# A change to a kernel

A Trainium2 kernel in raw Bass. Each change is traced through the code before it is run; then its result is given, and at the end why.

## The inputs

From the reference program:

~~~python
kernel_name = 'mk_perceiver_d2_seqx_r4_3bd6bf'
~~~

The reference program's inputs, by name, type and shape:

~~~text
x: float32 [1, 128, 256]
ctx_1024: float32 [1, 12544, 256]
mask_BxS2_bk0: bool [1, 12544]
L0_xattn_Wq: float32 [256, 1024]
L0_xattn_Wkv: float32 [256, 2048]
L0_xattn_Wo: float32 [1024, 256]
L0_xattn_bo: float32 [256]
L0_attn_alpha: float32 []
L0_attn_Wq: float32 [256, 256]
L0_attn_bq: float32 [256]
L0_attn_Wk: float32 [256, 256]
L0_attn_bk: float32 [256]
L0_attn_Wv: float32 [256, 256]
L0_attn_bv: float32 [256]
L0_attn_W_o: float32 [16, 16, 16]
L0_attn_Wfc: float32 [256, 256]
L0_attn_bfc: float32 [256]
L0_ffn_Wg: float32 [256, 8]
L0_ffn_bg: float32 [8]
L0_ffn_W1: float32 [8, 256, 512]
L0_ffn_b1: float32 [8, 512]
L0_ffn_W2: float32 [8, 512, 256]
L0_ffn_b2: float32 [8, 256]
L1_xattn_W: float32 [256, 256]
L1_xattn_b: float32 [256]
L1_attn_W_xproj: float32 [256, 96]
L1_attn_W_dt: float32 [64, 256]
L1_attn_b_dt: float32 [256]
L1_attn_A_log: float32 [256, 16]
L1_attn_D: float32 [256]
L1_ffn_gate_w: float32 [32, 256]
L1_ffn_gate_bias: float32 [32]
L1_ffn_expert_gate: float32 [32, 128, 256]
L1_ffn_expert_up: float32 [32, 128, 256]
L1_ffn_expert_down: float32 [32, 256, 128]
L1_ffn_shared_gate: float32 [256, 256]
L1_ffn_shared_up: float32 [256, 256]
L1_ffn_shared_down: float32 [256, 256]
~~~

## The kernel

This version passes the check below. Parts that the changes do not touch are left out, as marked.

~~~python
from contextlib import ExitStack
import concourse.bass as bass
from concourse import mybir
F32 = mybir.dt.float32
F32R = mybir.dt.float32r
BF16 = mybir.dt.bfloat16
I32 = mybir.dt.int32
U8 = mybir.dt.uint8
ALU = mybir.AluOpType
ACT = mybir.ActivationFunctionType
AX_X = mybir.AxisListType.X
P = 128
# ... lines 13 to 16 left out
NT = 7
CK = NT * P
HK = CK // 2
H0, DH0 = 16, 64
# ... lines 21 to 28 left out
def build(nc, t, out):
    with ExitStack() as top:
        def sb(name, shape, dt=F32, ctx=top):
            return ctx.enter_context(nc.sbuf_tensor(name, shape, dt))
        ps = top.enter_context(nc.psum_tensor("ps", [P, 8, 512], F32))
        named = {}
        def sem(name):
            if name not in named:
                named[name] = top.enter_context(nc.semaphore(name))
            return named[name]
# ... lines 39 to 70 left out
        def norm_vector(dve, n):
# ... lines 72 to 77 left out
            nc.vector.tensor_scalar(xn[:, :], res[:, :], mv[:, 0:1], rstd[:, 0:1], ALU.subtract,
# ... lines 79 to 131 left out
def stage_context(nc, t, sb, sem, link, ps, norms, v):
# ... lines 133 to 135 left out
    steps = H0 * chunks
# ... lines 137 to 140 left out
    W = H0 * DH0
    WG = HG * DH0
    PAIRS = H0 // 2
    V_AT = (0, 1, 2, 3, 4, 5, 7)
    v_steps = [u for u in range(steps - HG) if u % HG in V_AT]
    with ExitStack() as keep:
        U = sb("U", [P, H0, P], F32, keep)
        den = sb("den", [P, H0], F32, keep)
        rden = sb("rden", [P, H0], F32, keep)
# ... lines 150 to 158 left out
        pT = [sb(f"pT{i}", [P, NT, 2, P], F32R, keep) for i in range(2)]
        osb = sb("osb", [P, P], F32, keep)
        nm = sb("nm", [P, 2, H0], F32, keep)
# ... lines 162 to 177 left out
        S = [ps[:, 2 * i:2 * i + 2, 0:HK] for i in range(2)]
        turned = ps[:, 4:6, :].rearrange("p b n -> p (b n)")
        pT_ps = turned[:, 0:CK].rearrange("p (t q) -> p t q", q=P)
# ... lines 181 to 196 left out
        with nc.Block() as block:
            @block.sync
            def _(sp):
# ... lines 200 to 217 left out
                sp.wait_ge(sem("pv_done"), steps - HG)
# ... lines 219 to 221 left out
            def _(pool):
                def split_context(c):
                    b = c % 2
                    pool.wait_ge(sem("rawT_in"), 16 * (c + 1))
                    if c >= 2:
                        pool.wait_ge(sem("piece_done"), H0 * (c - 1))
                    nc.gpsimd.tensor_copy(cTh[b][:, :, :], raw[:, :, :]).then_inc(sem("cT_split"), 1)
                    pool.wait_ge(sem("cT_split"), 2 * c + 1)
                    nc.gpsimd.tensor_tensor(cTl[b][:, :, :], raw[:, :, :], cTh[b][:, :, :].bitcast(F32),
                                            ALU.subtract).then_inc(sem("cT_split"), 1)
                def split_value_weight(part, n):
                    pool.wait_ge(sem("wv_in"), 16 * n)
                    link(pool, nc.gpsimd.tensor_copy(wvh[:, :, part], wv[:, :, part]), "pool_chain")
                    nc.gpsimd.tensor_tensor(wvl[:, :, part], wv[:, :, part], wvh[:, :, part].bitcast(F32),
                                            ALU.subtract).then_inc(sem("wv_split"), 1)
                def split_values(j):
                    g, i = j // NT + 1, j % NT
                    pool.wait_ge(sem("vraw_ready"), j + 1)
                    if g == 1:
                        pool.wait_ge(sem("q_done"), 1)
                        pool.wait_ge(sem("wk_split"), 4)
                    else:
                        pool.wait_ge(sem("pv_done"), HG * (g - 1))
                    link(pool, nc.gpsimd.tensor_copy(v_high(g, i), by_head(Vraw[:, j % 2, :])), "pool_chain")
                    nc.gpsimd.tensor_tensor(v_low(g, i), by_head(Vraw[:, j % 2, :]), v_high(g, i).bitcast(F32),
                                            ALU.subtract).then_inc(sem("v_split"), 1)
                link(pool, nc.gpsimd.memset(v["zero"][:, :], 0.0), "pool_chain")
                link(pool, nc.gpsimd.memset(v["ident"][:, :], 0.0), "pool_chain")
                nc.gpsimd.affine_select(out=v["ident"][:, :], in_=v["ident"][:, :], compare_op=ALU.not_equal,
                                        fill=1.0, base=0, pattern=[[1, P]],
                                        channel_multiplier=-1).then_inc(sem("ident_ready"), 1)
                link(pool, nc.gpsimd.memset(v["minus_half"][:, :], -0.5), "pool_chain")
                norm_pool(pool, 0)
                split_context(0)
                split_value_weight(left, 1)
                split_value_weight(right, 2)
                split_context(1)
                link(pool, nc.gpsimd.memset(v["ones"][:, :], 1.0), "pool_chain")
                link(pool, nc.gpsimd.memset(v["row0"][:, :], 0.0), "pool_chain")
                nc.gpsimd.memset(v["row0"][0:1, :], 1.0)
                link(pool, nc.gpsimd.memset(v["hmask"][:, :], 1.0), "pool_chain")
                link(pool, nc.gpsimd.affine_select(out=v["hmask"][:, :], in_=v["hmask"][:, :], compare_op=ALU.is_ge,
                                                   fill=0.0, base=0, pattern=[[-DH1, HPT]],
                                                   channel_multiplier=1), "pool_chain")
                nc.gpsimd.affine_select(out=v["hmask"][:, :], in_=v["hmask"][:, :], compare_op=ALU.is_ge,
                                        fill=0.0, base=DH1 - 1, pattern=[[DH1, HPT]], channel_multiplier=-1)
                nc.gpsimd.affine_select(out=v["tri"][:, :], in_=v["ones"][:, :], compare_op=ALU.is_ge,
                                        fill=0.0, base=0, pattern=[[1, P]], channel_multiplier=-1)
                link(pool, nc.gpsimd.memset(v["below"][:, :, :], 1.0), "pool_chain")
                nc.gpsimd.affine_select(out=v["below"][:, :, :], in_=v["below"][:, :, :], compare_op=ALU.is_gt,
                                        fill=0.0, base=0, pattern=[[1, E1], [-1, E1]], channel_multiplier=0)
                nc.gpsimd.iota(v["disti"][:, 0, :], pattern=[[2, P]], base=0, channel_multiplier=-2)
                nc.gpsimd.iota(v["disti"][:, 1, :], pattern=[[-2, P]], base=0,
                               channel_multiplier=2).then_inc(sem("consts_ready"), 1)
                for u in range(steps - HG):
                    if u in v_steps:
                        split_values(v_steps.index(u))
                    elif u % H0 == H0 - 2 and u // H0 + 2 < chunks:
                        split_context(u // H0 + 2)
            @block.scalar
            def _(act):
                act.wait_ge(sem("q_done"), 1)
                nc.scalar.activation(qh[:, :, :], q_ps(ps), ACT.Copy, scale=SCALE).then_inc(sem("qh_ready"), 1)
                def high_parts(p):
                    act.wait_ge(sem("piece_done"), p + 1)
                    if p // 2 >= RING:
                        act.wait_ge(sem("scores_done"), p // 2 - RING + 1)
                    slot, cols = piece_of(p)
                    nc.scalar.copy(Kh[:, slot, cols], ps[:, piece_bank(p), 0:HK]).then_inc(sem("kh_ready"), 1)
                def exp_step(u):
                    par, h, b = (u // H0) % 2, u % H0, u % 8
                    act.wait_ge(sem("max_done"), u + 1)
                    if u >= 8:
                        act.wait_ge(sem("u_added"), u - 7)
                    nc.scalar.activation(al[:, b:b + 1], nm[:, 1 - par, h:h + 1], ACT.Exp,
                                         bias=nm[:, par, h:h + 1], scale=-1.0)
                    nc.scalar.activation(prob[:, :, :], S[u % 2], ACT.Exp, bias=nm[:, par, h:h + 1],
                                         scale=1.0, accum_out=rs[:, b:b + 1]).then_inc(sem("exp_done"), 1)
                for p in range(AHEAD):
                    high_parts(p)
                for i in range(NT):
                    act.wait_ge(sem("v_done"), i + 1)
                    nc.scalar.copy(v_high(0, i), by_head(ps[:, first_bank(i), :])).then_inc(sem("first_vh"), 1)
                    if i == 2:
                        exp_step(0)
# ... lines 307 to 320 stand in the diff
                        act.wait_ge(sem("heads_turned"), 1)
                        nc.scalar.copy(oT[:, 0:4, :].rearrange("p m q -> p (m q)"), ps[:, 7, :]).then_inc(sem("oT_ready"), 1)
                act.wait_ge(sem("heads_turned"), 2)
                nc.scalar.copy(oT[:, 4:7, :].rearrange("p m q -> p (m q)"), ps[:, 7, 0:3 * P]).then_inc(sem("oT_ready"), 1)
                act.wait_ge(sem("heads_turned"), 3)
                nc.scalar.copy(oT[:, 7, :], ps[:, 4, 0:P]).then_inc(sem("oT_ready"), 1)
            @block.vector
            def _(dve):
                nc.vector.memset(U[:, :, :].rearrange("p h c -> p (h c)"), 0.0)
                nc.vector.memset(den[:, :], 0.0)
                link(dve, nc.vector.memset(nm[:, :, :].rearrange("p a h -> p (a h)"), BIG), "post_chain")
                dve.wait_ge(sem("x_in"), 16)
                norm_vector(dve, 0)
                def split_key_weight(part, n):
                    dve.wait_ge(sem("wk_in"), 16 * n)
                    nc.vector.tensor_copy(wkh[:, :, part], wk[:, :, part]).then_inc(sem("wk_split"), 1)
                    dve.wait_ge(sem("wk_split"), 2 * n - 1)
                    nc.vector.tensor_tensor(wkl[:, :, part], wk[:, :, part], wkh[:, :, part].bitcast(F32),
                                            ALU.subtract).then_inc(sem("wk_split"), 1)
                def low_parts(p):
                    dve.wait_ge(sem("kh_ready"), p + 1)
                    slot, cols = piece_of(p)
                    nc.vector.tensor_tensor(Kl[:, slot, cols], ps[:, piece_bank(p), 0:HK], Kh[:, slot, cols].bitcast(F32),
                                            ALU.subtract).then_inc(sem("kl_ready"), 1)
                def max_step(u):
                    par, h = (u // H0) % 2, u % H0
                    dve.wait_ge(sem("max_done"), u)
                    dve.wait_ge(sem("scores_done"), u // 2 + 1)
                    nc.vector.tensor_reduce(nmx[:, :], S[u % 2], mybir.AxisListType.XY, ALU.max,
                                            negate=True).then_inc(sem("chunk_max"), 1)
                    dve.wait_ge(sem("chunk_max"), u + 1)
                    nc.vector.tensor_scalar(nm[:, par, h:h + 1], nmx[:, :], nm[:, 1 - par, h:h + 1], None,
                                            ALU.min).then_inc(sem("max_done"), 1)
                def add_parts(u):
                    dve.wait_ge(sem("pv_done"), u + 1)
                    nc.vector.tensor_reduce(osb[:, :], OT_ps.rearrange("p (a q) -> p q a", a=2), AX_X,
                                            ALU.add).then_inc(sem("o_added"), 1)
                def update_sums(u):
                    h, b = u % H0, u % 8
                    dve.wait_ge(sem("p_turned"), u + 3)
                    nc.vector.scalar_tensor_tensor(U[:, h, :], U[:, h, :], al[:, b:b + 1], O_ps,
                                                   ALU.mult, ALU.add).then_inc(sem("u_added"), 1)
                def scale_sums(m):
                    h = 2 * m
                    dve.wait_ge(sem("u_added"), steps - H0 + h + 2)
                    nc.vector.reciprocal(rden[:, h:h + 2], den[:, h:h + 2])
                    link(dve, nc.vector.tensor_tensor(U[:, h:h + 2, 0:DH0], U[:, h:h + 2, 0:DH0], U[:, h:h + 2, DH0:P],
                                                      ALU.add), "post_chain")
                    nc.vector.tensor_tensor(U[:, h, :].rearrange("p (s c) -> p s c", s=2), U[:, h:h + 2, 0:DH0],
                                            rden[:, h:h + 2].unsqueeze(2).broadcast_to([P, 2, DH0]),
                                            ALU.mult).then_inc(sem("U_scaled"), 1)
                split_key_weight(left, 1)
                dve.wait_ge(sem("qh_ready"), 1)
                nc.vector.scalar_tensor_tensor(ql[:, :, :], q_ps(ps), SCALE, qh[:, :, :].bitcast(F32), ALU.mult,
                                               ALU.subtract).then_inc(sem("ql_ready"), 1)
                split_key_weight(right, 2)
                for p in range(AHEAD):
                    low_parts(p)
                for i in range(NT):
                    dve.wait_ge(sem("first_vh"), i + 1)
                    nc.vector.tensor_tensor(v_low(0, i), by_head(ps[:, first_bank(i), :]), v_high(0, i).bitcast(F32),
                                            ALU.subtract).then_inc(sem("first_vl"), 1)
                    if i == 1:
                        max_step(0)
                max_step(1)
                for u in range(steps):
# ... lines 387 to 403 stand in the diff
                        add_parts(u - 1)
                    if u >= steps - H0 + 3 and u % 2 == 1:
                        scale_sums((u - (steps - H0) - 3) // 2)
                update_sums(steps - 2)
                add_parts(steps - 1)
                update_sums(steps - 1)
                scale_sums(PAIRS - 1)
                dve.wait_ge(sem("y0_done"), 1)
                nc.vector.tensor_tensor(res[:, :], res[:, :], ps[:, 0, 0:D], ALU.add).then_inc(sem("res_ready"), 1)
            @block.tensor
            def _(pe):
                pe.wait_ge(sem("ident_ready"), 1)
                norm_tensor(pe, 0)
                pe.wait_ge(sem("wq_in"), 16)
                for m in range(PAIRS):
                    for k in range(KT):
                        mm = nc.tensor.matmul(ps[:, m // 4, (m % 4) * P:(m % 4 + 1) * P], wq[:, k, m * P:(m + 1) * P],
                                              xnT[:, k, :], start=(k == 0), stop=(k == KT - 1))
                mm.then_inc(sem("q_done"), 1)
                def piece(p):
                    c, m, half, n = p // H0, (p % H0) // 2, p % 2, 0
                    for w, x in ((wkh, cTh[c % 2]), (wkl, cTh[c % 2]), (wkh, cTl[c % 2])):
                        if p == 0 and n == KT:
                            pe.wait_ge(sem("wk_split"), 2)
                        if p % H0 == 0 and n == 2 * KT:
                            pe.wait_ge(sem("cT_split"), 2 * c + 2)
                        for k in range(KT):
                            mm = nc.tensor.matmul(ps[:, piece_bank(p), 0:HK], w[:, k, m * P:(m + 1) * P],
                                                  x[:, k, half * HK:(half + 1) * HK],
                                                  start=(n == 0), stop=(n == 3 * KT - 1))
                            n += 1
                    mm.then_inc(sem("piece_done"), 1)
                def values(g, i, bank):
                    c, n = g // 2, 0
                    cols = (left, right)[g % 2]
                    for x, w in ((cTh[c % 2], wvh), (cTl[c % 2], wvh), (cTh[c % 2], wvl)):
                        for k in range(KT):
                            mm = nc.tensor.matmul(ps[:, bank, :], x[:, k, i * P:(i + 1) * P], w[:, k, cols],
                                                  start=(n == 0), stop=(n == 3 * KT - 1))
                            n += 1
                    mm.then_inc(sem("v_done"), 1)
                def scores(pair):
                    m, slot = pair % PAIRS, pair % RING
                    for half in range(2):
                        keys, n = slice(half * HK, (half + 1) * HK), 0
                        for w, x in ((qh, Kh), (qh, Kl), (ql, Kh)):
                            for s in range(2):
                                mm = nc.tensor.matmul(S[s][:, half, :], w[halves[s], m, :], x[halves[s], slot, keys],
                                                      start=(n == 0), stop=(n == 2))
                            n += 1
                    mm.then_inc(sem("scores_done"), 1)
                def turn_sums(u):
                    pe.wait_ge(sem("o_added"), u + 1)
                    return nc.tensor.transpose(O_ps, osb[:, :], ident[:, :])
                def weighted_sum(u):
                    h, g = u % H0, u // HG
                    pe.wait_ge(sem("pTl_ready"), u + 1)
                    if u >= 1:
                        pe.wait_ge(sem("o_added"), u)
                    if h % HG == 0:
                        if g == 0:
                            pe.wait_ge(sem("first_vl"), NT)
                        else:
                            pe.wait_ge(sem("v_split"), NT * g)
                    for k in range(NT):
                        mm = nc.tensor.matmul(OT_ps, V[g % 2][:, k, h % HG, :],
                                              pT[u % 2][:, k, :, :].rearrange("p a q -> p (a q)"),
                                              start=(k == 0), stop=(k == NT - 1))
                    mm.then_inc(sem("pv_done"), 1)
                def turn_heads(pairs, bank):
                    pe.wait_ge(sem("U_scaled"), pairs[-1] + 1)
                    for i, m in enumerate(pairs):
                        mm = nc.tensor.transpose(ps[:, bank, i * P:(i + 1) * P], U[:, 2 * m, :], ident[:, :])
                    mm.then_inc(sem("heads_turned"), 1)
                def project(pairs):
                    for m in pairs:
                        mm = nc.tensor.matmul(ps[:, 0, 0:D], oT[:, m, :], wo[:, m, :], start=False,
                                              stop=(m == PAIRS - 1))
                    return mm
                pe.wait_ge(sem("cT_split"), 1)
                pe.wait_ge(sem("wk_split"), 1)
                piece(0)
                piece(1)
                piece(2)
                piece(3)
                pe.wait_ge(sem("ql_ready"), 1)
                pe.wait_ge(sem("kl_ready"), 2)
                scores(0)
                pe.wait_ge(sem("wv_split"), 1)
                for i in range(NT):
                    if i < 3:
                        pe.wait_ge(sem("kl_ready"), i + 2)
                    else:
                        pe.wait_ge(sem("first_vl"), i - 1)
                    values(0, i, first_bank(i))
                pe.wait_ge(sem("kl_ready"), AHEAD)
                pe.wait_ge(sem("first_vl"), 1)
                pe.wait_ge(sem("wk_split"), 4)
                pe.wait_ge(sem("wv_split"), 2)
# ... lines 503 to 508 stand in the diff
                        pe.wait_ge(sem("u_added"), u - 2)
                    for k in range(NT):
                        mm = nc.tensor.transpose(pT_ps[:, k, :],
                                                 prob[:, :, :].rearrange("p a n -> p (a n)")[:, k * P:(k + 1) * P],
                                                 ident[:, :])
# ... lines 514 to 522 stand in the diff
                        if j == 0:
                            pe.wait_ge(sem("first_vl"), NT)
                        else:
                            pe.wait_ge(sem("vraw_ready"), j)
                        if u >= 2:
                            pe.wait_ge(sem("o_added"), u - 1)
                        if gn % 2 == 0 and i == 0:
                            pe.wait_ge(sem("cT_split"), gn + 2)
                        values(gn, i, 6)
                    p = u + AHEAD
                    if p < steps:
                        if p == AHEAD:
                            pe.wait_ge(sem("first_vl"), NT)
                        pe.wait_ge(sem("kl_ready"), p)
                        piece(p)
                    if u >= 1:
                        if u in v_steps:
                            pe.wait_ge(sem("vraw_ready"), v_steps.index(u) + 1)
                        weighted_sum(u - 1)
                    if u == steps - 1:
                        pe.wait_ge(sem("consts_ready"), 1)
                        pe.wait_ge(sem("post_in"), 32)
                        nc.tensor.matmul(ps[:, 0, 0:D], ones[0:1, :], v["brow"][0:1, 0:D], start=True, stop=False)
                        pe.wait_ge(sem("oT_ready"), 1)
                        project(range(0, 4))
                    if u == steps - 3:
                        pe.wait_ge(sem("kl_ready"), steps)
                        turn_heads((0, 1, 2, 3), 7)
                pe.wait_ge(sem("u_added"), steps - 2)
                turn_sums(steps - 2).then_inc(sem("p_turned"), 1)
                weighted_sum(steps - 1)
                turn_heads((4, 5, 6), 7)
                pe.wait_ge(sem("u_added"), steps - 1)
                turn_sums(steps - 1).then_inc(sem("p_turned"), 1)
                pe.wait_ge(sem("oT_ready"), 2)
                project(range(4, 7))
                turn_heads((7,), 4)
                pe.wait_ge(sem("oT_ready"), 3)
                project((7,)).then_inc(sem("y0_done"), 1)
def stage_mix1(nc, t, sb, sem, link, ps, norms, v):
    norm_vector, norm_pool, norm_tensor = norms
    res, xnT = v["res"], v["xnT"]
    wg, wu, wd, below = v["wg"], v["wu"], v["wd"], v["below"]
    FACTOR = 2.5
    EB = 4
    blocks = [range(e, min(e + EB, EA)) for e in range(0, EA, EB)]
    with ExitStack() as own:
        sc = sb("f_sc", [P, E1], F32, own)
        ch = sb("f_ch", [P, E1], F32, own)
        best = sb("f_best", [P, GR, 8], F32, own)
        gs = sb("f_gs", [P, GR], F32, own)
        gsel = sb("f_gsel", [P, GR], F32, own)
        grank = sb("f_grank", [P, GR], F32, own)
        gw = sb("f_gw", [P, GR, GR], F32, own)
        gt = sb("f_gt", [P, GR, GR], F32, own)
        top = sb("f_top", [P, TE], F32, own)
        over = sb("f_over", [P, E1], F32, own)
        same = sb("f_same", [P, E1], F32, own)
        PAD = E1 // 2
        run = [sb(f"f_run{i}", [P, PAD + E1], F32, own) for i in range(2)]
        sel = sb("f_sel", [P, E1], F32, own)
        one = sb("f_one", [P, 2], F32, own)
        comb = sb("f_comb", [P, EA], F32, own)
        gate = [sb(f"f_gate{i}", [P, EB * F1], F32, own) for i in range(2)]
        act_ = [sb(f"f_act{i}", [P, EB, P], F32, own) for i in range(2)]
        acc = [res[:, :], sb("f_acc", [P, D], F32, own)[:, :]]
        def y_of(n, j):
            return ps[:, 4 + 2 * (n % 2) + j // 2, (j % 2) * D:(j % 2 + 1) * D]
        with nc.Block() as block:
            @block.vector
            def _(dve):
                for i in range(2):
                    nc.vector.memset(run[i][:, 0:PAD], 0.0)
                norm_vector(dve, 5)
                def gated(n):
                    b, w = n % 2, len(blocks[n]) * P
                    dve.wait_ge(sem("gate_ready"), n + 1)
                    if n >= 2:
                        dve.wait_ge(sem("y5_part"), EB // 2 * (n - 1))
                    nc.vector.tensor_tensor(act_[b][:, :, :].rearrange("p e q -> p (e q)")[:, 0:w], gate[b][:, 0:w],
# ... lines 603 to 704 left out
def stage_scan(nc, t, sb, sem, link, ps, norms, v):
# ... lines 706 to 711 left out
    with ExitStack() as own:
# ... lines 713 to 736 left out
        with nc.Block() as block:
# ... lines 738 to 780 left out
            def _(dve):
# ... lines 782 to 790 left out
                steps = 0
                def halved(op):
                    nonlocal steps
                    for cols in (slice(0, D // 2), slice(D // 2, D)):
                        if steps >= 2:
                            dve.wait_ge(sem("softplus_steps"), steps - 1)
                        op(cols).then_inc(sem("softplus_steps"), 1)
                        steps += 1
# ... lines 799 to 807 left out
                dve.wait_ge(sem("softplus_steps"), steps)
# ... lines 809 to 888 left out
def stage_relu_context(nc, t, sb, sem, link, ps, norms, v):
# ... lines 890 to 893 left out
    with ExitStack() as own:
# ... lines 895 to 917 left out
        S = ps[:, 2:4, 0:HK]
# ... lines 919 to 927 left out
        with nc.Block() as block:
# ... lines 929 to 940 left out
            def _(pool):
                norm_pool(pool, 3)
                def split_low(b):
                    nc.gpsimd.tensor_tensor(cTl[:, :, :], raw[b][:, :, :], cTh[:, :, :].bitcast(F32),
                                            ALU.subtract).then_inc(sem("dcTl_ready"), 1)
                def keys_low(g):
                    nc.gpsimd.tensor_tensor(part(kTl, g), part(kT, g), part(kTh, g).bitcast(F32),
                                            ALU.subtract).then_inc(sem("dkTl_ready"), 1)
# ... lines 949 to 967 left out
            def _(act):
# ... lines 969 to 984 left out
                def exp_step(b):
                    nc.scalar.activation(al[:, b:b + 1], nm[:, 1 - b:2 - b], ACT.Exp, bias=nm[:, b:b + 1], scale=-1.0)
                    nc.scalar.activation(prob[:, :, :], S, ACT.Exp, bias=nm[:, b:b + 1], scale=1.0,
                                         accum_out=rs[:, b:b + 1]).then_inc(sem("dexp_done"), 1)
# ... lines 989 to 997 left out
                exp_step(0)
                def round_of(i, end):
                    for b in range(2):
# ... lines 1001 to 1013 left out
                        if more:
# ... lines 1015 to 1019 left out
                            exp_step(1 - b)
# ... lines 1021 to 1024 left out
            def _(dve):
# ... lines 1026 to 1032 left out
                nc.vector.tensor_tensor(ql[:, :, :], qT[:, :, :], qh[:, :, :].bitcast(F32),
                                        ALU.subtract).then_inc(sem("dq_split"), 1)
# ... lines 1035 to 1038 left out
                def rows_low(b, n):
                    hi = kNh[b][:, tiles_of(n), :].rearrange("p a d -> p (a d)").bitcast(F32)
                    nc.vector.tensor_tensor(kNl[b][:, tiles_of(n), :].rearrange("p a d -> p (a d)"),
                                            ps[:, KB[n], 0:hi.shape[1]], hi, ALU.subtract).then_inc(sem("dkNl_ready"), 1)
# ... lines 1043 to 1058 left out
                def round_of(i, end):
                    for b in range(2):
# ... lines 1061 to 1068 left out
                        for n, tiles in enumerate(PG):
                            dve.wait_ge(sem("dpTh_ready"), i * 4 + (2 * b + n + 1))
                            cols = slice(tiles[0] * P, (tiles[-1] + 1) * P)
                            nc.vector.tensor_tensor(pTl[:, cols], ps[:, 4 + n, 0:len(tiles) * P],
                                                    pTh[:, cols].bitcast(F32), ALU.subtract).then_inc(sem("dpTl_ready"), 1)
# ... lines 1074 to 1098 left out
            def _(pe):
# ... lines 1100 to 1114 left out
                def scores(b, low_parts):
                    halves = [slice(half * HK, (half + 1) * HK) for half in range(2)]
                    for half, cols in enumerate(halves):
                        nc.tensor.matmul(S[:, half, :], one_b[:, :], mneg[b][:, cols], start=True, stop=False)
                    for n, (q, c) in enumerate(((qh, kTh), (ql, kTh), (qh, kTl))):
                        if n == 2:
                            pe.wait_ge(sem("dkTl_ready"), low_parts)
                        for half, cols in enumerate(halves):
                            for k in range(KT):
                                mm = nc.tensor.matmul(S[:, half, :], q[:, k, :], c[:, k, cols], start=False,
                                                      stop=(n == 2 and k == KT - 1))
                    mm.then_inc(sem("ds_done"), 1)
# ... lines 1127 to 1149 left out
                scores(0, KG)
                def round_of(i, end):
                    for b in range(2):
# ... lines 1153 to 1167 left out
                        if more:
# ... lines 1169 to 1173 left out
                            scores(1 - b, i * (2 * KG) + KG * (b + 2))
# ... lines 1175 to 1202 left out
def stage_mix0(nc, t, sb, sem, link, ps, norms, v):
# ... lines 1204 to 1207 left out
    with ExitStack() as own:
# ... lines 1209 to 1219 left out
        with nc.Block() as block:
            @block.gpsimd
            def _(pool):
# ... lines 1223 to 1226 left out
                nc.gpsimd.tensor_tensor(v["d_wxl"][:, :, :], v["wx"][:, :, :], v["d_wxh"][:, :, :].bitcast(F32),
                                        ALU.subtract).then_inc(sem("wx_split"), 1)
# ... lines 1229 to 1231 left out
                nc.gpsimd.tensor_tensor(v["d_cTl"][:, :, :], v["d_raw0"][:, :, :], v["d_cTh"][:, :, :].bitcast(F32),
                                        ALU.subtract).then_inc(sem("dcTl_ready"), 1)
# ... lines 1234 to 1325 left out
def stage_band(nc, t, sb, sem, link, ps, norms, v):
# ... lines 1327 to 1330 left out
    with ExitStack() as own:
# ... lines 1332 to 1354 left out
        with nc.Block() as block:
# ... lines 1356 to 1374 left out
            def _(pool):
                norm_pool(pool, 1)
                pool.wait_ge(sem("s1_max"), 1)
                nc.gpsimd.tensor_tensor(part(s, 0), part(s, 0), heads(mx, 0).unsqueeze(2).broadcast_to([P, HPT, P]),
                                        ALU.subtract).then_inc(sem("s1_shifted0"), 1)
            @block.vector
            def _(dve):
# ... lines 1382 to 1385 left out
                link(dve, nc.vector.tensor_tensor(diff[:, :], xnT[:, :, P - 1], xnT[:, :, P - 2], ALU.subtract), "band_chain")
# ... lines 1387 to 1419 left out
                nc.vector.tensor_tensor(part(s, 1), part(s, 1), heads(mx, 1).unsqueeze(2).broadcast_to([P, HPT, P]),
                                        ALU.subtract).then_inc(sem("s1_shifted"), 1)
# ... lines 1422 to 1508 left out
def layout(inputs):
# ... lines 1510 to 1519 left out
    t = {
# ... lines 1521 to 1523 left out
        "wk0": rows(a["L0_xattn_Wkv"][:, :H0 * DH0]),
        "wv0": rows(a["L0_xattn_Wkv"][:, H0 * DH0:]),
# ... lines 1526 to 1559 left out
~~~

## The check

Each version is built for the chip and then run in the instruction-level simulator with its race detector on. The run must end, and the outputs must be finite and agree with the reference within bounds. A version can fail by a data race, a semaphore race, a deadlock, NaN or inf, wrong values, a read of memory that it has not written, or a refusal by the build. The simulator fills memory that was never written with NaN and refuses most reads of bytes that still belong to an earlier tile.

## Change 1, to the kernel above

~~~diff
--- before.py
+++ after.py
@@ -307,14 +307,14 @@
                 for u in range(steps):
                     act.wait_ge(sem("p_turned"), u + 1)
                     nc.scalar.activation(pT[u % 2][:, :, 0, :], pT_ps, ACT.Copy).then_inc(sem("pTh_ready"), 1)
+                    if u + 1 < steps:
+                        exp_step(u + 1)
                     if u in v_steps:
                         j = v_steps.index(u)
                         act.wait_ge(sem("v_done"), NT + j + 1)
                         if j >= 2:
                             act.wait_ge(sem("v_split"), j - 1)
                         nc.scalar.copy(Vraw[:, j % 2, :], ps[:, 6, :]).then_inc(sem("vraw_ready"), 1)
-                    if u + 1 < steps:
-                        exp_step(u + 1)
                     if u + AHEAD < steps:
                         high_parts(u + AHEAD)
                     if u == steps - 2:
@@ -387,17 +387,16 @@
                     h, b = u % H0, u % 8
                     if 1 <= u and u - 1 + AHEAD < steps:
                         low_parts(u - 1 + AHEAD)
-                    dve.wait_ge(sem("pTh_ready"), u + 1)
-                    nc.vector.tensor_tensor(pT[u % 2][:, :, 1, :], pT_ps, pT[u % 2][:, :, 0, :].bitcast(F32),
-                                            ALU.subtract).then_inc(sem("pTl_ready"), 1)
                     if u % 2 == 1 and u + 1 < steps:
                         max_step(u + 1)
                     if u >= 2:
                         update_sums(u - 2)
-                    if u >= H0:
-                        dve.wait_ge(sem("u_added"), u - H0 + 1)
+                    dve.wait_ge(sem("exp_done"), u + 1)
                     nc.vector.tensor_scalar(den[:, h:h + 1], den[:, h:h + 1], al[:, b:b + 1],
                                             rs[:, b:b + 1], ALU.mult, ALU.add)
+                    dve.wait_ge(sem("pTh_ready"), u + 1)
+                    nc.vector.tensor_tensor(pT[u % 2][:, :, 1, :], pT_ps, pT[u % 2][:, :, 0, :].bitcast(F32),
+                                            ALU.subtract).then_inc(sem("pTl_ready"), 1)
                     if u % 2 == 1 and u + 2 < steps:
                         max_step(u + 2)
                     if u >= 1:
@@ -503,6 +502,9 @@
                 for u in range(steps):
                     h, g = u % H0, u // HG
                     pe.wait_ge(sem("exp_done"), u + 1)
+                    if u % 2 == 1 and u + 1 < steps:
+                        pe.wait_ge(sem("kl_ready"), u + 3)
+                        scores((u + 1) // 2)
                     if u >= 1:
                         pe.wait_ge(sem("pTl_ready"), u)
                     if u >= 3:
@@ -514,9 +516,6 @@
                     if u >= 2:
                         mm = turn_sums(u - 2)
                     mm.then_inc(sem("p_turned"), 1)
-                    if u % 2 == 1 and u + 1 < steps:
-                        pe.wait_ge(sem("kl_ready"), u + 3)
-                        scores((u + 1) // 2)
                     if u in v_steps:
                         j = v_steps.index(u)
                         gn, i = g + 1, V_AT.index(u % HG)
~~~

### Trace

1. Hunks in diff order.
   - ACT loop: `exp_step(u + 1)` moves ahead of the `Vraw` copy. It touches S, `prob`, `al`, `rs`, `exp_done`, and bank 6 through `Vraw`.
   - DVE loop: the `pT[..., 1, :]` subtraction and its `pTh_ready` wait move below `max_step(u + 1)`, `update_sums(u - 2)` and the `den` update. The `u_added >= u - H0 + 1` wait goes, and `exp_done >= u + 1` comes in.
   - PE, two hunks: `scores((u + 1) // 2)` and its `kl_ready` wait move ahead of the transposes of step u. It writes banks 0 to 3.

2. Does the early `scores` overwrite a live S? At u=1, `scores(1)` writes S[0] and S[1] for heads 2 and 3. PE has passed `exp_done >= 2`, so ACT has read S[0] for head 0 and S[1] for head 1. Each exp waited `max_done`, so the DVE maxima are finished too. At u=17, `exp_done >= 18` does the same. At u=steps-1 no score is issued. This closes at the `exp_done` wait.

3. Is `kl_ready >= u + 3` reachable at its earlier place? The prologue issues pieces 0 to 3 and waits `kl_ready >= AHEAD`, after an earlier wait for 4. The value of AHEAD is left out, but those lines imply at least 4. At u=1 the count needed is 4. At u=3 it is 6, while `piece(2 + AHEAD)` already waited for 2+AHEAD, which is at least 6. No new cycle.

4. Can ACT and DVE block each other? For u=1, ACT runs `exp_step(2)` on `max_done >= 3`. DVE runs `max_step(2)` before waiting for pTh, on `scores_done >= 2`, now issued before the transposes. For u=2, `exp_step(3)` uses `max_step(3)` from DVE trip 1, and that runs after pTl(1), whose pTh came before ACT's exp. `update_sums(u - 2)` needs `p_turned >= u + 1`, and PE's trip u needs only `pTl_ready >= u`. At the last trip ACT makes pTh without another exp. No deadlock shows.

5. Is `prob` overwritten early? `exp_step(u + 1)` follows `p_turned >= u + 1`, after the seven transposes of step u have read it. The delayed `Vraw` copy still precedes `weighted_sum(u - 1)` in bank 6 by `vraw_ready`, so bank 6 keeps its order.

6. Does dropping the `u_added` wait expose `den`? At u=16, `den[:, 0:1]` was last written at u=0. `exp_done >= 17` follows ACT's `max_done >= 17`, whose DVE increment comes long after that write. `al` and `rs` for u are ready by the same `exp_done`. Their slots, modulo 8, are reused only after `u_added` covers `update_sums(u - 8)`, which follows that `den` read. Closed.

7. What shares a bank with the moved `update_sums`? It reads `O_ps`, whose definition is left out. The printed lines narrow its place. S fills 448 columns of each of banks 0 to 3. `values` overwrites all of bank 6 without waiting for the current `u_added`, so a live O_ps cannot sit there. `turned` spans 1024 columns of banks 4 and 5, and `pT_ps` takes 896 of them. The remaining 128 columns, bank 5 columns 384 to 511, fit `O_ps` exactly. Bank 7 would have only 64 spare columns beside a 448-column piece.

8. Are the two readers of bank 5 ordered? PE signals `p_turned` = u+1. ACT then runs `activation(pT[u % 2][:, :, 0, :], pT_ps, ...)`, reading banks 4 and 5. DVE's `update_sums(u - 2)` waits `p_turned >= u + 1` and reads `O_ps`. At u=2 both are released by value 3. Before the change, DVE first passed `pTh_ready >= u + 1`, so ACT's read had completed. That wait now stands after `update_sums`. Neither `exp_done` nor `max_step(u + 1)` replaces it: both concern other work and neither follows ACT's copy of step u.

9. Is read against read harmless? The Trainium skill's PSUM page says ScalarE and VectorE reads of one bank and quadrant collide even on disjoint columns, raise PSUM_COLLISION, and mostly return wrong data. Both operands cover all 128 partitions, so all quadrants meet. The same pair recurs at every u from 2 to steps-1. PE's next transposes still wait `u_added` and `pTl_ready`, so no write joins it.

10. The score, exp, den and liveness moves close. The fault left is the unordered ACT and DVE access to bank 5, first at u=2. It depends on O_ps lying there, inferred by elimination, and on the detector counting two reads as a bank conflict. The forecast is a PSUM bank conflict; if two reads are allowed, the version would pass.

Verdict before the run: it fails with a data race (chance of passing: 45 in 100).

### Result

The version failed with a data race.

~~~text
PsumBankConflict: PSUM bank conflict (core 0): Activation READ(ps) and the earlier DVE READ(ps) both use PSUM bank 5, partitions 0-31, and nothing orders them: the earlier instruction is DVE instruction #40 and engine Activation is only synchronized with DVE instructions through #38.
Prior Instruction I-3831 : DVE TensorScalarPtr wait:S[p_turned]>=3 out=[dt.float32@U_set:[[2048, 128], [1, 128]]] in=[dt.float32@U_set:[[2048, 128], [1, 128]], dt.float32@al_set:[[8, 128], [1, 1]], dt.float32@ps_set+2944:[[4096, 128], [1, 128]]] op0=AluOpType.mult reverse0=False op1=AluOpType.add reverse1=False apply_transpose=False is_tensor_scalar_addr=False is_scalar_tensor_tensor=True is_tensor_tensor_scan=False negate_second_output=False  update:S[u_added]++1
Current Instruction I-1205 : ACT Activation wait:S[p_turned]>=3 out=[dt.float32r@pT0_set:[[1792, 128], [256, 7], [1, 128]]] in=[dt.float32@ps_set+2048:[[4096, 128], [1, 896]], 0, 1, 0] func=ActivationFunctionType.Copy  update:S[pTh_ready]++1
Prior Instruction Traceback:
  File 
~~~

## Trying a fix

Step 8 found this fault. At u=2 DVE's TensorScalarPtr is `update_sums(0)`, reading ps+2944, bank 5 column 384. ACT's Activation copies 896 elements from ps+2048 into pT0. Both wait `p_turned` >= 3. DVE must pass `pTh_ready` >= u + 1 before `update_sums`.

~~~diff
--- before.py
+++ after.py
@@ -390,4 +390,5 @@
                     if u % 2 == 1 and u + 1 < steps:
                         max_step(u + 1)
+                    dve.wait_ge(sem("pTh_ready"), u + 1)
                     if u >= 2:
                         update_sums(u - 2)
@@ -395,5 +396,4 @@
                     nc.vector.tensor_scalar(den[:, h:h + 1], den[:, h:h + 1], al[:, b:b + 1],
                                             rs[:, b:b + 1], ALU.mult, ALU.add)
-                    dve.wait_ge(sem("pTh_ready"), u + 1)
                     nc.vector.tensor_tensor(pT[u % 2][:, :, 1, :], pT_ps, pT[u % 2][:, :, 0, :].bitcast(F32),
                                             ALU.subtract).then_inc(sem("pTl_ready"), 1)
~~~

`pTh_ready` >= u + 1 completes ACT's copy before `update_sums(u - 2)` reads bank 5. The wait stays below `max_step(u + 1)`, so ACT's copy of step u needs nothing DVE still withholds. In the tail, `turn_sums(steps - 2)` waits `o_added` >= steps - 1, which follows the last subtraction, so the late pTl is covered. The remaining risk lies in left-out bank and ring definitions. Chance of passing: 88 in 100.

The patched version passed the check.

The run confirms the order that the patch adds; the patched version was not run on a chip. It is a cure. It gives up the overlap of `update_sums(u - 2)` and the `den` update with ACT's copy, and keeps the early `scores`, `exp_step` and `max_step(u + 1)`. The try's "so" does not hold: ACT's copy of step u comes before `exp_step(u + 1)`, so it would not need `max_step(u + 1)` wherever the wait stood. "DVE must pass" is too strong: ACT waiting `u_added` >= u - 1 before its copy, from u = 2, would also order the pair, untested.

## Why change 1 failed

The skill's PSUM page decides the case: two engines may not use one bank and quadrant at the same time, reads included. Before change 1, DVE's `pTh_ready` wait and the subtraction stood ahead of `update_sums(u - 2)`, so ACT's read had completed. A chip could be harmed too, whenever the two reads overlap in time, since that page measured this pairing as raising an error, with mostly wrong data.

The trace in hindsight. The forecast was right. Step 8 decided it, with the layout from step 7, a guess by elimination that the message's offsets bear out. The doubt in step 10 whether two reads count as a conflict is settled too: they do.

Step 4 is false in "PE's trip u needs only `pTl_ready >= u`". The transposes also follow `exp_done` >= u + 1, on odd trips with a score to issue `kl_ready` >= u + 3, and from u = 3 `u_added` >= u - 2; `turn_sums(u - 2)` waits `o_added` >= u - 1. At u = 3 those are 4, 6, 1 and 2. Earlier trips or ACT's exp supply them, so no deadlock follows, as the patched version's run shows.

Step 5's placing of `weighted_sum` in bank 6 rests on the unprinted `OT_ps`.

To carry over. When a wait for another engine's PSUM access is moved below a PSUM access of the waiting engine, work out the banks of both operands: disjoint columns of one bank and quadrant still need an order, even when both accesses are reads.
